# Reordering of Vector-engine work in the pair slot: LayerNorm statistics, the output scale and their semaphore counts

A Trainium2 kernel in raw Bass, reviewed for correctness before it was run.

## The reference

~~~python
import numpy as np
import jax
import jax.numpy as jnp
def _softmax(x, axis=-1):
    return jax.nn.softmax(x, axis=axis)
def _gelu(x):
    return jax.nn.gelu(x, approximate=True)
def _silu(x):
    return jax.nn.silu(x)
def _sigmoid(x):
    return jax.nn.sigmoid(x)
def _layernorm(x, axis=-1, eps=1e-05):
    m = jnp.mean(x, axis=axis, keepdims=True)
    v = jnp.var(x, axis=axis, keepdims=True)
    return (x - m) / jnp.sqrt(v + eps)
def _scatter_add(tgt, idx, src, axis=0):
    return tgt.at[idx].add(src)
def _segment_sum(src, seg, n):
    return jax.ops.segment_sum(src, seg, n)
kernel_name = 'mk_xattn_ffn_d1_seqx_r8_e0f634'
def setup_inputs(seed: int=0):
    np.random.seed(seed)
    _w = jnp.asarray
    def _rec_inputs():
        import jax
        import jax.numpy as jnp
        _rk = jax.random.key(seed)
        x = -0.0002928 + 1 * jax.random.normal(jax.random.fold_in(_rk, 1), (128, 64, 128), jnp.float32)
        _lenS = 64 - jax.random.randint(jax.random.fold_in(_rk, 7), (128,), 0, max(1, 64 // 4) + 1, jnp.int32)
        _lenS2 = 64 - jax.random.randint(jax.random.fold_in(_rk, 8), (128,), 0, max(1, 64 // 4) + 1, jnp.int32)
        _ctx_1024P = jax.random.normal(jax.random.fold_in(_rk, 11), (128, 16, 128), jnp.float32)
        _ctx_1024c = jax.random.dirichlet(jax.random.fold_in(_rk, 511), 0.3 * jnp.ones((16,), jnp.float32), (128, 64))
        _ctx_1024t = jnp.einsum('bsk,bkd->bsd', _ctx_1024c, _ctx_1024P)
        _ctx_1024t = _ctx_1024t * jax.lax.rsqrt(jnp.mean(jnp.square(_ctx_1024t)) + 1e-12) * 0.953939
        ctx_1024 = -1.39393e-06 + 0.999914 * (_ctx_1024t + 0.3 * jax.random.normal(jax.random.fold_in(_rk, 611), (128, 64, 128), jnp.float32))
        _validS = jnp.arange(64)[None, :] < _lenS[:, None]
        _validS2 = jnp.arange(64)[None, :] < _lenS2[:, None]
        _causal = jnp.tril(jnp.ones((64, 64), dtype=bool))
        mask_BxS2_bf0 = jnp.logical_not(jnp.ones((128, 64), dtype=bool))
        return (x, ctx_1024, mask_BxS2_bf0)
    x, ctx_1024, mask_BxS2_bf0 = _rec_inputs()
    def _L0_xattn_setup():
        import jax, jax.numpy as jnp
        import numpy as np
        DIM = 128
        HEADS = 16
        DIM_HEAD = 64
        INNER = HEADS * DIM_HEAD
        B, N = (2, 256)
        SCALE = DIM_HEAD ** (-0.5)
        key = jax.random.key(seed)
        ks = jax.random.split(key, 9)
        s_in = 1.0 / np.sqrt(DIM)
        s_inner = 1.0 / np.sqrt(INNER)
        return {'q': jax.random.normal(ks[0], (B, N, DIM), jnp.float32), 'k': jax.random.normal(ks[1], (B, N, DIM), jnp.float32), 'v': jax.random.normal(ks[2], (B, N, DIM), jnp.float32), 'Wq': jax.random.normal(ks[3], (DIM, INNER), jnp.float32) * s_in, 'Wk': jax.random.normal(ks[4], (DIM, INNER), jnp.float32) * s_in, 'Wv': jax.random.normal(ks[5], (DIM, INNER), jnp.float32) * s_in, 'Wo': jax.random.normal(ks[6], (INNER, DIM), jnp.float32) * s_inner, 'bo': jax.random.normal(ks[7], (DIM,), jnp.float32) * s_inner, 'mask': jnp.zeros((B, N), dtype=bool)}
    _L0_xattn_all = _L0_xattn_setup()
    _L0_xattn_in = {k: v for k, v in _L0_xattn_all.items() if k in ('Wq', 'Wk', 'Wv', 'Wo', 'bo')}
    del _L0_xattn_all
    def _L0_ffn_setup():
        import jax, jax.numpy as jnp
        import numpy as np
        HIDDEN = 128
        INNER = 512
        def _weight_quant(w):
            scale = 1.0 / jnp.clip(jnp.mean(jnp.abs(w)), 1e-05)
            wq = jnp.clip(jnp.round(w * scale), -1.0, 1.0) / scale
            return w + jax.lax.stop_gradient(wq - w)
        def _act_quant(x):
            scale = 127.0 / jnp.clip(jnp.max(jnp.abs(x), axis=-1, keepdims=True), 1e-05)
            xq = jnp.clip(jnp.round(x * scale), -128.0, 127.0) / scale
            return x + jax.lax.stop_gradient(xq - x)
        def _bitlinear(x, w):
            return jnp.einsum('bsi,oi->bso', _act_quant(x), _weight_quant(w))
        key = jax.random.key(seed)
        k0, k1, k2, k3 = jax.random.split(key, 4)
        x = jax.random.normal(k0, (4, 256, HIDDEN), dtype=jnp.float32)
        w_gate = jax.random.normal(k1, (INNER, HIDDEN), dtype=jnp.float32) / np.sqrt(HIDDEN)
        w_up = jax.random.normal(k2, (INNER, HIDDEN), dtype=jnp.float32) / np.sqrt(HIDDEN)
        w_down = jax.random.normal(k3, (HIDDEN, INNER), dtype=jnp.float32) / np.sqrt(INNER)
        return {'x': x, 'w_gate': w_gate, 'w_up': w_up, 'w_down': w_down}
    _L0_ffn_all = _L0_ffn_setup()
    _L0_ffn_in = {k: v for k, v in _L0_ffn_all.items() if k in ('w_gate', 'w_up', 'w_down')}
    del _L0_ffn_all
    return {'x': x, 'ctx_1024': ctx_1024, 'mask_BxS2_bf0': mask_BxS2_bf0, 'L0_xattn_Wq': _L0_xattn_in['Wq'], 'L0_xattn_Wk': _L0_xattn_in['Wk'], 'L0_xattn_Wv': _L0_xattn_in['Wv'], 'L0_xattn_Wo': _L0_xattn_in['Wo'], 'L0_xattn_bo': _L0_xattn_in['bo'], 'L0_ffn_w_gate': _L0_ffn_in['w_gate'], 'L0_ffn_w_up': _L0_ffn_in['w_up'], 'L0_ffn_w_down': _L0_ffn_in['w_down']}
def reference(x, ctx_1024, mask_BxS2_bf0, L0_xattn_Wq, L0_xattn_Wk, L0_xattn_Wv, L0_xattn_Wo, L0_xattn_bo, L0_ffn_w_gate, L0_ffn_w_up, L0_ffn_w_down):
    import jax
    import jax.numpy as jnp
    def _L0_xattn_ref(q, k, v, Wq, Wk, Wv, Wo, bo, mask):
        import jax, jax.numpy as jnp
        import numpy as np
        DIM = 128
        HEADS = 16
        DIM_HEAD = 64
        INNER = HEADS * DIM_HEAD
        B, N = (2, 256)
        SCALE = DIM_HEAD ** (-0.5)
        b, n, _ = q.shape
        h, d = (HEADS, DIM_HEAD)
        def split_heads(x):
            return x.reshape(b, n, h, d).transpose(0, 2, 1, 3)
        qh = split_heads(q @ Wq)
        kh = split_heads(k @ Wk)
        vh = split_heads(v @ Wv)
        dots = jnp.einsum('bhid,bhjd->bhij', qh, kh) * SCALE
        mask_value = -jnp.finfo(dots.dtype).max
        dots = jnp.where(mask[:, None, None, :], mask_value, dots)
        causal = jnp.triu(jnp.ones((n, n), dtype=bool), k=1)
        dots = jnp.where(causal[None, None, :, :], mask_value, dots)
        attn = jax.nn.softmax(dots, axis=-1)
        out = jnp.einsum('bhij,bhjd->bhid', attn, vh)
        out = out.transpose(0, 2, 1, 3).reshape(b, n, h * d)
        return out @ Wo + bo
    def _L0_ffn_ref(x, w_gate, w_up, w_down):
        import jax, jax.numpy as jnp
        import numpy as np
        HIDDEN = 128
        INNER = 512
        def _weight_quant(w):
            scale = 1.0 / jnp.clip(jnp.mean(jnp.abs(w)), 1e-05)
            wq = jnp.clip(jnp.round(w * scale), -1.0, 1.0) / scale
            return w + jax.lax.stop_gradient(wq - w)
        def _act_quant(x):
            scale = 127.0 / jnp.clip(jnp.max(jnp.abs(x), axis=-1, keepdims=True), 1e-05)
            xq = jnp.clip(jnp.round(x * scale), -128.0, 127.0) / scale
            return x + jax.lax.stop_gradient(xq - x)
        def _bitlinear(x, w):
            return jnp.einsum('bsi,oi->bso', _act_quant(x), _weight_quant(w))
        gate = jax.nn.silu(_bitlinear(x, w_gate))
        up = _bitlinear(x, w_up)
        return _bitlinear(gate * up, w_down)
    x = x + _L0_xattn_ref(_layernorm(x, axis=-1), ctx_1024, ctx_1024, L0_xattn_Wq, L0_xattn_Wk, L0_xattn_Wv, L0_xattn_Wo, L0_xattn_bo, mask_BxS2_bf0)
    x = x + _L0_ffn_ref(_layernorm(x, axis=-1), L0_ffn_w_gate, L0_ffn_w_up, L0_ffn_w_down)
    return x
_drawn_inputs = setup_inputs
def setup_inputs(seed=0):
    import zlib
    import numpy as np
    out = dict(_drawn_inputs(seed))
    spreads = {}
    factors = {}
    for name, (base, spread) in spreads.items():
        noise = np.random.default_rng([zlib.crc32(name.encode()), seed]).standard_normal(out[name].shape)
        drawn = base * np.exp(spread * noise) if base else spread * noise
        out[name] = jnp.asarray(drawn.astype(out[name].dtype))
    for name, factor in factors.items():
        out[name] = (out[name] * factor).astype(out[name].dtype)
    return out
~~~

## The kernel before

This version passed the check below.

~~~python
import math
from contextlib import ExitStack
import numpy as np
import concourse.bass as bass
from concourse import mybir
F32 = mybir.dt.float32
F32R = mybir.dt.float32r
BF16 = mybir.dt.bfloat16
U8 = mybir.dt.uint8
ALU = mybir.AluOpType
ACT = mybir.ActivationFunctionType
AX = mybir.AxisListType.X
P = 128
FLT_MAX = float(np.finfo(np.float32).max)
ROUND = 1.5 * 2.0**23
EPS_LN = 1e-5
EPS_Q = 1e-5
QMAX = 127.0
def build(nc, x, ctx, mask, wq, wk, wv, wo, bo, w_gate, w_up, w_down, ident, causal, chooser, out):
    B, S, D = x.shape
    INNER = wq.shape[1]
    DH = 64
    H = INNER // DH
    HP = H // 2
    F = w_gate.shape[0]
    FB = F // P
    PAIRS = B * S // P
    GP = 4
    GROUPS = PAIRS // GP
    BODY = 2 * GP
    BODIES = PAIRS // BODY
    BANK = 512
    SCALE = DH ** -0.5
    assert D == P and 2 * S == P and H == 16 and PAIRS % BODY == 0 and F == BANK
    tok = lambda a: a.rearrange("b s d -> (b s) d").rearrange("(g q p) d -> g p q d", q=GP, p=P)
    x_g, ctx_g, out_g = tok(x), tok(ctx), tok(out)
    with ExitStack() as es:
        sb = lambda name, shape, dt=F32: es.enter_context(nc.sbuf_tensor(name, shape, dt))
        sem = lambda name: es.enter_context(nc.semaphore(name))
        ps = lambda name, n: es.enter_context(nc.psum_tensor(name, [P, n * BANK], F32))
        ps_s = ps("ps_s", 2)
        ps_kv = ps("ps_kv", 2)
        ps_a = ps("ps_a", 1)
        ps_b = ps("ps_b", 1)
        ps_g = ps("ps_g", 1)
        ps_u = ps("ps_u", 1)
        id_sb = sb("id_sb", [P, P])
        causal_sb = sb("causal_sb", [P, S])
        bo_sb = sb("bo_sb", [P, D])
        m_hi = sb("m_hi", [P, 2, HP, D], F32R)
        m_lo = sb("m_lo", [P, 2, HP, D], F32R)
        n_sb = sb("n_sb", [P, 2, HP, D])
        wg_t = sb("wg_t", [P, F], BF16)
        wu_t = sb("wu_t", [P, F], BF16)
        wd_t = sb("wd_t", [P, FB, D], BF16)
        ws = sb("ws", [P, 3])
        ws_rec = sb("ws_rec", [P, 3])
        ws_half = sb("ws_half", [P, 1])
        neg_half = sb("neg_half", [P, 1])
        neg_round = sb("neg_round", [P, 1])
        bias_sb = sb("bias_sb", [P, PAIRS, S])
        ctx_in = [sb(f"ctx_in{i}", [P, GP, D]) for i in range(2)]
        x_in = [sb(f"x_in{i}", [P, GP, D]) for i in range(2)]
        x_res = [sb(f"x_res{i}", [P, GP, D]) for i in range(2)]
        xn = [sb(f"xn{i}", [P, GP, D]) for i in range(2)]
        ctx_t = [sb(f"ctx_t{i}", [P, GP * P]) for i in range(2)]
        xn_t = [sb(f"xn_t{i}", [P, GP * P]) for i in range(2)]
        ct_hi = sb("ct_hi", [P, GP * P], F32R)
        ct_lo = sb("ct_lo", [P, GP * P], F32R)
        kp = [sb(f"kp{i}", [P, H, GP * P]) for i in range(2)]
        x1 = [sb(f"x1_{i}", [P, GP, D]) for i in range(2)]
        vp = [sb(f"vp{i}", [P, 2, HP, D]) for i in range(2)]
        prob = [sb(f"prob{i}", [P, H, S]) for i in range(2)]
        prob_t = sb("prob_t", [P, HP, P])
        row_max = [sb(f"row_max{i}", [P, H]) for i in range(2)]
        row_sum = sb("row_sum", [P, H])
        row_rec = [sb(f"row_rec{i}", [P, H]) for i in range(2)]
        st1, mv1, ve1, rs1 = sb("st1", [P, 6]), sb("mv1", [P, 2]), sb("ve1", [P, 1]), sb("rs1", [P, 1])
        st2, mv2, ve2, rs2 = sb("st2", [P, 6]), sb("mv2", [P, 2]), sb("ve2", [P, 1]), sb("rs2", [P, 1])
        xn2 = sb("xn2", [P, D])
        xq = sb("xq", [P, D])
        xq_t = sb("xq_t", [P, P], BF16)
        amax2, clip2, qs2 = sb("amax2", [P, 1]), sb("clip2", [P, 1]), sb("qs2", [P, 1])
        g_half = sb("g_half", [P, 4])
        h_scale = sb("h_scale", [P, 4])
        o_scale = sb("o_scale", [P, 4])
        tanh_sb = sb("tanh_sb", [P, F])
        gated = sb("gated", [P, F])
        hid = sb("hid", [P, F])
        hid_q = sb("hid_q", [P, F])
        hid_t = sb("hid_t", [P, FB, P], BF16)
        amax3, clip3, rec3, qs3 = (sb(n, [P, 1]) for n in ("amax3", "clip3", "rec3", "qs3"))
        scratch = kp[1][:, :, :].rearrange("p a b -> p (a b)")
        cut = lambda i, n=1024: scratch[:, i * 1024:i * 1024 + n]
        w_raw = [cut(0), cut(1), cut(2)]
        w_t = [cut(3 + i).rearrange("p (a d) -> p a d", d=D) for i in range(3)]
        wo_sb = cut(6).rearrange("p (a d) -> p a d", d=D)
        f_raw = kp[0][:, :, :].rearrange("p a b -> p (a b)")[:, 0:3 * F].rearrange("p (w f) -> p w f", w=3)
        tern = [hid, hid_q, gated]
        ones_sb = xn2
        f_sum = row_sum
        mask_u8 = sb("mask_u8", [2, PAIRS * S], U8)
        mask_bf = sb("mask_bf", [2, PAIRS * S], BF16)
        choose_f = sb("choose_f", [2, P])
        choose = sb("choose", [2, P], BF16)
        wqkv_in, wo_in, ffn_in, id_in, mask_in, small_in = (sem(n) for n in (
            "wqkv_in", "wo_in", "ffn_in", "id_in", "mask_in", "small_in"))
        ctx_loaded = [sem(f"ctx_loaded{i}") for i in range(2)]
        x_loaded = [sem(f"x_loaded{i}") for i in range(2)]
        xres_loaded = [sem(f"xres_loaded{i}") for i in range(2)]
        stored = [sem(f"stored{i}") for i in range(2)]
        const_set, absum_done, mean_ready, mean_done, tern_step = (sem(n) for n in (
            "const_set", "absum_done", "mean_ready", "mean_done", "tern_step"))
        wt_ready, wt_act, wt_dve, tern_t, tern_evac = (sem(n) for n in (
            "wt_ready", "wt_act", "wt_dve", "tern_t", "tern_evac"))
        m_ready, m_hi_done, m_lo_done, n_ready, n_done = (sem(n) for n in (
            "m_ready", "m_hi_done", "m_lo_done", "n_ready", "n_done"))
        mask_step, maskrow_ready, bias_done = sem("mask_step"), sem("maskrow_ready"), sem("bias_done")
        ctxt_ready, xnt_ready, k_ready, v_ready, scores_ready = (sem(n) for n in (
            "ctxt_ready", "xnt_ready", "k_ready", "v_ready", "scores_ready"))
        pt_ready, attn_ready, xqt_ready, gate_ready, up_ready, ht_ready, down_ready = (sem(n) for n in (
            "pt_ready", "attn_ready", "xqt_ready", "gate_ready", "up_ready", "ht_ready", "down_ready"))
        ctxt_evac, xnt_evac, k_evac, v_evac, pt_evac, xqt_evac, ht_evac, exp_done, tanh_done = (sem(n) for n in (
            "ctxt_evac", "xnt_evac", "k_evac", "v_evac", "pt_evac", "xqt_evac", "ht_evac", "exp_done", "tanh_done"))
        ctlo_ready, biased, max_done, sum_step, ln1_step, xn_ready = (sem(n) for n in (
            "ctlo_ready", "biased", "max_done", "sum_step", "ln1_step", "xn_ready"))
        x1_done, ln2_step, xq_ready, h_step, hq_ready, x2_done = (sem(n) for n in (
            "x1_done", "ln2_step", "xq_ready", "h_step", "hq_ready", "x2_done"))
        shifted, normed, rstd1_done, rstd2_done, xres_ready = (sem(n) for n in (
            "shifted", "normed", "rstd1_done", "rstd2_done", "xres_ready"))
        LN1_STEPS, LN2_STEPS, H_STEPS = 3, 9, 7
        def live(it, c, back=0):
            return not isinstance(it, int) or 0 <= BODY * it + c - back < PAIRS
        def group_ahead(it, c, n):
            return not isinstance(it, int) or 2 * it + c // GP + n < GROUPS
        def slots(eng, slot, tail):
            for c in range(BODY):
                slot(0, c)
            with eng.Fori(1, BODIES - 1) as it:
                for c in range(BODY):
                    slot(it, c)
            for c in range(BODY + tail):
                slot(BODIES - 1, c)
        block = es.enter_context(nc.Block())
        @block.sync
        def _(sp):
            sp.dma_start(id_sb[:], ident).then_inc(id_in, 16)
            for w, dst in zip((wq, wk, wv), w_raw):
                sp.dma_start(dst, w).then_inc(wqkv_in, 16)
            for w, t in enumerate((w_gate, w_up)):
                sp.dma_start(f_raw[:, w, :].rearrange("p (a d) -> p a d", d=D),
                             t.rearrange("(a p) d -> p a d", p=P)).then_inc(ffn_in, 16)
            sp.dma_start(f_raw[:, 2, :], w_down).then_inc(ffn_in, 16)
            sp.dma_start(wo_sb, wo.rearrange("(a p) e -> p a e", p=P)).then_inc(wo_in, 16)
            for g in range(2):
                sp.dma_start(x_in[g][:], x_g[g]).then_inc(x_loaded[g], 16)
                sp.dma_start(ctx_in[g][:], ctx_g[g]).then_inc(ctx_loaded[g], 16)
            sp.dma_start(mask_u8[:, :].rearrange("b (p j) -> b p j", j=S),
                         mask.rearrange("(p b) j -> b p j", b=2)).then_inc(mask_in, 16)
            sp.dma_start(causal_sb[:], causal).then_inc(small_in, 16)
            sp.dma_start(choose_f[:], chooser).then_inc(small_in, 16)
            sp.dma_start(bo_sb[:], bo.rearrange("(o d) -> o d", o=1).broadcast_to([P, D])).then_inc(small_in, 16)
            sp.dma_start(x_res[0][:], x_g[0]).then_inc(xres_loaded[0], 16)
            def group(it, par):
                g = 2 * it + par
                dyn = lambda v, k: v[g + k] if isinstance(it, int) else v[bass.ds(g + k, 1)].rearrange(
                    "o p q d -> (o p) q d")
                if group_ahead(it, par * GP, 2):
                    sp.wait_ge(xn_ready, GP * g + GP)
                    sp.dma_start(x_in[par][:], dyn(x_g, 2)).then_inc(x_loaded[par], 16)
                    sp.wait_ge(ctxt_ready, g + 1)
                    sp.dma_start(ctx_in[par][:], dyn(ctx_g, 2)).then_inc(ctx_loaded[par], 16)
                if group_ahead(it, par * GP, 1):
                    if not isinstance(it, int) or g:
                        sp.wait_ge(x1_done, GP * g)
                    sp.dma_start(x_res[1 - par][:], dyn(x_g, 1)).then_inc(xres_loaded[1 - par], 16)
                if not isinstance(it, int) or g:
                    sp.wait_ge(x2_done, GP * g)
                    sp.dma_start(dyn(out_g, -1), x1[1 - par][:]).then_inc(stored[1 - par], 16)
            for par in range(2):
                group(0, par)
            with sp.Fori(1, BODIES - 1) as it:
                for par in range(2):
                    group(it, par)
            for par in range(2):
                group(BODIES - 1, par)
            sp.wait_ge(x2_done, PAIRS)
            sp.dma_start(out_g[GROUPS - 1], x1[1][:]).then_inc(stored[1], 16)
            for i in range(2):
                sp.wait_ge(stored[i], 16 * BODIES)
        @block.tensor
        def _(pe):
            mm = nc.tensor.matmul
            banks = [ps_s[:, 0:BANK], ps_s[:, BANK:], ps_kv[:, 0:BANK], ps_kv[:, BANK:],
                     ps_a[:, :], ps_b[:, :], ps_g[:, :], ps_u[:, :]]
            pe.wait_ge(id_in, 16)
            pe.wait_ge(wqkv_in, 48)
            for w in range(3):
                for half in range(2):
                    for k in range(4):
                        a = 4 * half + k
                        t = nc.tensor.transpose(banks[2 * w + half][:, k * P:(k + 1) * P],
                                                w_raw[w][:, a * P:(a + 1) * P], id_sb[:])
                    t.then_inc(wt_ready, 1)
            pe.wait_ge(absum_done, 3)
            pe.wait_ge(const_set, 3)
            mm(ps_g[:, 0:3], ones_sb[:], f_sum[:, 0:3], start=True, stop=True).then_inc(mean_ready, 1)
            for w in range(3):
                pe.wait_ge(tern_step, 3 * w + 3)
                if w == 0:
                    pe.wait_ge(mean_done, 1)
                if w == 2:
                    pe.wait_ge(tern_evac, 1)
                dst = (ps_g, ps_u, ps_g)[w]
                for k in range(4):
                    t = nc.tensor.transpose(dst[:, k * P:(k + 1) * P], tern[w][:, k * P:(k + 1) * P], id_sb[:])
                t.then_inc(tern_t, 1)
            pe.wait_ge(wt_act, 3)
            pe.wait_ge(wt_dve, 3)
            for par in range(2):
                r = slice(DH * par, DH * par + DH)
                for half in range(2):
                    for k in range(4):
                        a = 4 * half + k
                        t = mm(banks[2 * par + half][:, k * P:(k + 1) * P], w_t[1][r, a, :], w_t[0][r, a, :],
                               start=True, stop=True)
                    t.then_inc(m_ready, 1)
            pe.wait_ge(wo_in, 16)
            pe.wait_ge(tern_evac, 3)
            for par in range(2):
                r = slice(DH * par, DH * par + DH)
                for half in range(2):
                    for k in range(4):
                        a = 4 * half + k
                        t = mm(banks[4 + 2 * par + half][:, k * P:(k + 1) * P], w_t[2][r, a, :], wo_sb[r, a, :],
                               start=True, stop=True)
                    t.then_inc(n_ready, 1)
            pe.wait_ge(mask_step, 2)
            for k in range(8):
                if k < 4:
                    pe.wait_ge(m_lo_done, k + 1)
                else:
                    pe.wait_ge(n_done, k - 3)
                mm(banks[k], choose[:], mask_bf[:, k * BANK:(k + 1) * BANK],
                   start=True, stop=True).then_inc(maskrow_ready, 1)
            def transpose_group(par, first):
                for src, dst, done in ((ctx_in, ps_b, ctxt_ready), (xn, ps_a, xnt_ready)):
                    if src is xn:
                        pe.wait_ge(xn_ready, first[0])
                        if first[1] is not None:
                            pe.wait_ge(x1_done, first[1])
                    for k in range(GP):
                        t = nc.tensor.transpose(dst[:, k * P:(k + 1) * P], src[par][:, k, :], id_sb[:])
                    t.then_inc(done, 1)
            def k_unit(h, bank):
                dst = ps_kv[:, bank * BANK:(bank + 1) * BANK]
                hi, lo = m_hi[:, h % 2, h // 2, :], m_lo[:, h % 2, h // 2, :]
                mm(dst, hi, ct_hi[:], start=True, stop=False)
                mm(dst, hi, ct_lo[:], start=False, stop=False)
                mm(dst, lo, ct_hi[:], start=False, stop=True).then_inc(k_ready, 1)
            pe.wait_ge(bias_done, 8)
            pe.wait_ge(ctx_loaded[0], 16)
            transpose_group(0, (GP, None))
            pe.wait_ge(ctxt_evac, 2)
            pe.wait_ge(ctlo_ready, 1)
            for h in range(H):
                if h >= 2:
                    pe.wait_ge(k_evac, h - 1)
                k_unit(h, h % 2)
            def slot(it, c):
                s = BODY * it + c
                g, q, par = 2 * it + c // GP, c % GP, c // GP % 2
                if live(it, c) and q == 0 and group_ahead(it, c, 1):
                    pe.wait_ge(ctx_loaded[1 - par], 16 * (it + par + 1))
                    if live(it, c, 3):
                        pe.wait_ge(ht_evac, s - 2)
                    transpose_group(1 - par, (GP * g + 2 * GP, s - 1 if live(it, c, 2) else None))
                if live(it, c):
                    if q == 0:
                        pe.wait_ge(k_evac, 16 * g + 16)
                        pe.wait_ge(xnt_evac, g + 1)
                    if live(it, c, 1):
                        pe.wait_ge(biased, s)
                    for half in range(2):
                        for b in range(2):
                            cols = slice(q * P + b * S, q * P + b * S + S)
                            t = mm(ps_s[b * S:(b + 1) * S, half * BANK:(half + 1) * BANK], xn_t[par][:, cols],
                                   kp[par][:, half * 8:half * 8 + 8, cols], start=True, stop=True)
                    t.then_inc(scores_ready, 1)
                if live(it, c, 3):
                    pe.wait_ge(ht_evac, s - 2)
                    for k in range(FB):
                        t = mm(ps_g[:, 0:D], hid_t[:, k, :], wd_t[:, k, :], start=(k == 0), stop=(k == FB - 1))
                    t.then_inc(down_ready, 1)
                if live(it, c, 2):
                    if q == 0 and live(it, c) and group_ahead(it, c, 1):
                        pe.wait_ge(ctxt_evac, 2 * g + 4)
                    pe.wait_ge(xq_ready, s - 1)
                    nc.tensor.transpose(ps_b[:, 0:P], xq[:], id_sb[:]).then_inc(xqt_ready, 1)
                if live(it, c, 1):
                    pe.wait_ge(normed, s)
                    if q == 0 and live(it, c) and group_ahead(it, c, 1):
                        pe.wait_ge(xnt_evac, g + 2)
                    if live(it, c, 2):
                        pe.wait_ge(x1_done, s - 1)
                    for half, dst in enumerate((ps_a, ps_b)):
                        if half and live(it, c, 2):
                            pe.wait_ge(xqt_evac, s - 1)
                        for k in range(4):
                            a = 4 * half + k
                            t = nc.tensor.transpose(
                                dst[:, k * P:(k + 1) * P],
                                prob[(c - 1) % 2][:, 2 * a:2 * a + 2, :].rearrange("p h j -> p (h j)"), id_sb[:])
                        t.then_inc(pt_ready, 1)
                if live(it, c):
                    for u in range(4):
                        b, half = u // 2, u % 2
                        if u >= 2:
                            pe.wait_ge(v_evac, 4 * s + u - 1)
                        elif isinstance(it, int) and s > PAIRS - GP:
                            pe.wait_ge(v_evac, 4 * s + u - 1)
                        else:
                            pe.wait_ge(k_evac, 16 + 4 * s + u - 1)
                        for h2 in range(2):
                            t = mm(ps_kv[h2 * S:(h2 + 1) * S, (u % 2) * BANK:(u % 2 + 1) * BANK],
                                   ctx_t[par][:, q * P + b * S:q * P + b * S + S],
                                   n_sb[:, h2, 4 * half:4 * half + 4, :].rearrange("p a e -> p (a e)"),
                                   start=True, stop=True)
                        t.then_inc(v_ready, 1)
                if live(it, c, 2):
                    pe.wait_ge(xqt_evac, s - 1)
                    if live(it, c, 3):
                        pe.wait_ge(x2_done, s - 2)
                    mm(ps_g[:, :], xq_t[:], wg_t[:], start=True, stop=True).then_inc(gate_ready, 1)
                    mm(ps_u[:, :], xq_t[:], wu_t[:], start=True, stop=True).then_inc(up_ready, 1)
                if live(it, c, 1):
                    pe.wait_ge(pt_evac, 2 * s)
                    pe.wait_ge(v_evac, 4 * s)
                    for a in range(HP):
                        for b in range(2):
                            t = mm(ps_a[b * S:(b + 1) * S, 0:D], prob_t[:, a, b * S:(b + 1) * S],
                                   vp[(c - 1) % 2][:, b, a, :], start=(a == 0), stop=(a == HP - 1))
                    t.then_inc(attn_ready, 1)
                if live(it, c) and group_ahead(it, c, 1):
                    if q == 0:
                        pe.wait_ge(ctlo_ready, g + 2)
                    for u in range(4):
                        if u < 2:
                            pe.wait_ge(v_evac, 4 * s + 3 + u)
                        else:
                            pe.wait_ge(k_evac, 16 + 4 * s + u - 1)
                        k_unit(4 * q + u, u % 2)
                if live(it, c, 2):
                    pe.wait_ge(hq_ready, s - 1)
                    for k in range(FB):
                        t = nc.tensor.transpose(ps_b[:, k * P:(k + 1) * P], hid_q[:, k * P:(k + 1) * P], id_sb[:])
                    t.then_inc(ht_ready, 1)
            slots(pe, slot, 4 - 1)
        @block.scalar
        def _(act):
            copy = lambda dst, src, **kw: nc.scalar.activation(dst, src, ACT.Copy, **kw)
            banks = [ps_s[:, 0:BANK], ps_s[:, BANK:], ps_kv[:, 0:BANK], ps_kv[:, BANK:],
                     ps_a[:, :], ps_b[:, :], ps_g[:, :], ps_u[:, :]]
            flat = lambda t: t.rearrange("p a d -> p (a d)")
            for w in range(3):
                act.wait_ge(wt_ready, 2 * w + 1)
                copy(flat(w_t[w][:, 0:4, :]), banks[2 * w]).then_inc(wt_act, 1)
            for w, dst in enumerate((wg_t[:, :], wu_t[:, :], flat(wd_t[:, :, :]))):
                act.wait_ge(tern_t, w + 1)
                copy(dst, (ps_g, ps_u, ps_g)[w][:, :]).then_inc(tern_evac, 1)
            for k in range(4):
                act.wait_ge(m_ready, k + 1)
                copy(flat(m_hi[:, k // 2, 4 * (k % 2):4 * (k % 2) + 4, :]), banks[k], scale=SCALE).then_inc(m_hi_done, 1)
            for k in range(4):
                act.wait_ge(n_ready, k + 1)
                copy(flat(n_sb[:, k // 2, 4 * (k % 2):4 * (k % 2) + 4, :]), banks[4 + k]).then_inc(n_done, 1)
            def take_group(par, g):
                act.wait_ge(ctxt_ready, g + 1)
                copy(ctx_t[par][:], ps_b[:, :]).then_inc(ctxt_evac, 1)
                copy(ct_hi[:], ps_b[:, :]).then_inc(ctxt_evac, 1)
                act.wait_ge(xnt_ready, g + 1)
                copy(xn_t[par][:], ps_a[:, :]).then_inc(xnt_evac, 1)
            def take_k(par, h, n, bank):
                act.wait_ge(k_ready, n)
                copy(kp[par][:, h, :], ps_kv[:, bank * BANK:(bank + 1) * BANK]).then_inc(k_evac, 1)
            take_group(0, 0)
            for h in range(H):
                take_k(0, h, h + 1, h % 2)
            def slot(it, c):
                s = BODY * it + c
                g, q, par = 2 * it + c // GP, c % GP, c // GP % 2
                if live(it, c) and q == 0 and group_ahead(it, c, 1):
                    take_group(1 - par, g + 1)
                if live(it, c, 2):
                    act.wait_ge(xqt_ready, s - 1)
                    nc.scalar.activation(xq_t[:], ps_b[:, 0:P], ACT.Identity, bias=neg_round[:]).then_inc(xqt_evac, 1)
                if live(it, c, 1):
                    for half, src in enumerate((ps_a, ps_b)):
                        act.wait_ge(pt_ready, 2 * s - 1 + half)
                        copy(flat(prob_t[:, 4 * half:4 * half + 4, :]), src[:, :]).then_inc(pt_evac, 1)
                if live(it, c):
                    for u in range(4):
                        b, half = u // 2, u % 2
                        act.wait_ge(v_ready, 4 * s + u + 1)
                        copy(flat(vp[c % 2][:, b, 4 * half:4 * half + 4, :]),
                             ps_kv[:, (u % 2) * BANK:(u % 2 + 1) * BANK]).then_inc(v_evac, 1)
                    act.wait_ge(shifted, s + 1)
                    nc.scalar.activation(prob[c % 2][:], prob[c % 2][:], ACT.Exp).then_inc(exp_done, 1)
                if live(it, c, 2):
                    act.wait_ge(gate_ready, s - 1)
                    act.wait_ge(ln2_step, LN2_STEPS * (s - 1))
                    nc.scalar.activation(tanh_sb[:], ps_g[:, :], ACT.Tanh,
                                         scale=g_half[:, (c - 2) % 4:(c - 2) % 4 + 1]).then_inc(tanh_done, 1)
                if live(it, c) and group_ahead(it, c, 1):
                    for u in range(4):
                        take_k(1 - par, 4 * q + u, 16 + 4 * s + u + 1, u % 2)
                if live(it, c, 2):
                    act.wait_ge(ht_ready, s - 1)
                    nc.scalar.activation(flat(hid_t[:, :, :]), ps_b[:, :], ACT.Identity,
                                         bias=neg_round[:]).then_inc(ht_evac, 1)
            slots(act, slot, 3)
        @block.vector
        def _(dve):
            v = nc.vector
            v.memset(ones_sb[:], 1.0).then_inc(const_set, 1)
            v.memset(neg_half[:], -0.5).then_inc(const_set, 1)
            v.memset(neg_round[:], -ROUND).then_inc(const_set, 1)
            dve.wait_ge(ffn_in, 48)
            for w in range(3):
                v.tensor_reduce(f_sum[:, w:w + 1], f_raw[:, w, :], AX, ALU.add,
                                apply_absolute_value=True).then_inc(absum_done, 1)
            banks = [ps_s[:, 0:BANK], ps_s[:, BANK:], ps_kv[:, 0:BANK], ps_kv[:, BANK:],
                     ps_a[:, :], ps_b[:, :], ps_g[:, :], ps_u[:, :]]
            flat = lambda t: t.rearrange("p a d -> p (a d)")
            for w in range(3):
                dve.wait_ge(wt_ready, 2 * w + 2)
                v.tensor_copy(flat(w_t[w][:, 4:8, :]), banks[2 * w + 1]).then_inc(wt_dve, 1)
            dve.wait_ge(mean_ready, 1)
            v.tensor_scalar(ws[:], ps_g[:, 0:3], 1.0 / (F * D), EPS_Q, ALU.mult, ALU.max).then_inc(mean_done, 1)
            dve.wait_ge(mean_done, 1)
            v.reciprocal(ws_rec[:], ws[:]).then_inc(mean_done, 1)
            v.tensor_scalar(ws_half[:], ws[:, 0:1], 0.5, None, ALU.mult).then_inc(mean_done, 1)
            dve.wait_ge(mean_done, 3)
            for w in range(3):
                v.tensor_scalar(tern[w][:], f_raw[:, w, :], ws_rec[:, w:w + 1], ROUND,
                                ALU.mult, ALU.add).then_inc(tern_step, 1)
                dve.wait_ge(tern_step, 3 * w + 1)
                v.tensor_scalar(tern[w][:], tern[w][:], ROUND, 1.0, ALU.subtract, ALU.min).then_inc(tern_step, 1)
                dve.wait_ge(tern_step, 3 * w + 2)
                v.tensor_scalar(tern[w][:], tern[w][:], -1.0, None, ALU.max).then_inc(tern_step, 1)
            dve.wait_ge(mask_in, 16)
            dve.wait_ge(small_in, 48)
            v.tensor_copy(mask_bf[:], mask_u8[:]).then_inc(mask_step, 1)
            v.tensor_copy(choose[:], choose_f[:]).then_inc(mask_step, 1)
            for k in range(4):
                dve.wait_ge(m_hi_done, k + 1)
                v.scalar_tensor_tensor(flat(m_lo[:, k // 2, 4 * (k % 2):4 * (k % 2) + 4, :]), banks[k], SCALE,
                                       flat(m_hi[:, k // 2, 4 * (k % 2):4 * (k % 2) + 4, :]).bitcast(F32),
                                       ALU.mult, ALU.subtract).then_inc(m_lo_done, 1)
            def ln1_stats(par, q, t, first):
                if first is not None:
                    dve.wait_ge(x_loaded[par], first)
                v.bn_stats(st1[:], x_in[par][:, q, :]).then_inc(ln1_step, 1)
                dve.wait_ge(ln1_step, LN1_STEPS * t + 1)
                dve.wait_ge(const_set, 3)
                v.bn_aggr(mv1[:], st1[:]).then_inc(ln1_step, 1)
                dve.wait_ge(ln1_step, LN1_STEPS * t + 2)
                v.tensor_scalar(ve1[:], mv1[:, 1:2], EPS_LN, None, ALU.add).then_inc(ln1_step, 1)
            def ln1_apply(par, q, t):
                dve.wait_ge(rstd1_done, t + 1)
                v.tensor_scalar(xn[par][:, q, :], x_in[par][:, q, :], mv1[:, 0:1], rs1[:],
                                ALU.subtract, ALU.mult).then_inc(xn_ready, 1)
            def split_ctx(par, g):
                dve.wait_ge(ctxt_evac, 2 * g + 2)
                v.tensor_tensor(ct_lo[:], ctx_t[par][:], ct_hi[:].bitcast(F32), ALU.subtract).then_inc(ctlo_ready, 1)
            for t in range(GP):
                ln1_stats(0, t, t, 16 if t == 0 else None)
                ln1_apply(0, t, t)
            for k in range(8):
                dve.wait_ge(maskrow_ready, k + 1)
                n = BANK // S
                v.scalar_tensor_tensor(bias_sb[:, k * n:(k + 1) * n, :],
                                       banks[k].rearrange("p (n j) -> p n j", j=S), -FLT_MAX,
                                       causal_sb[:].rearrange("p (o j) -> p o j", o=1).broadcast_to([P, n, S]),
                                       ALU.mult, ALU.min).then_inc(bias_done, 1)
            split_ctx(0, 0)
            for t in range(GP, 2 * GP):
                ln1_stats(1, t - GP, t, 16 if t == GP else None)
                ln1_apply(1, t - GP, t)
            def slot(it, c):
                s = BODY * it + c
                g, q, par = 2 * it + c // GP, c % GP, c // GP % 2
                if live(it, c):
                    dve.wait_ge(scores_ready, s + 1)
                    pair_bias = bias_sb[:, s:s + 1, :] if isinstance(it, int) else bias_sb[:, bass.ds(s, 1), :]
                    v.tensor_tensor(prob[c % 2][:], ps_s[:, :].rearrange("p (h j) -> p h j", j=S),
                                    pair_bias.broadcast_to([P, H, S]), ALU.add).then_inc(biased, 1)
                    dve.wait_ge(biased, s + 1)
                    v.tensor_reduce(row_max[c % 2][:], prob[c % 2][:], AX, ALU.max).then_inc(max_done, 1)
                if live(it, c, 3):
                    dve.wait_ge(down_ready, s - 2)
                    d = (c - 3) % BODY
                    o = x1[d // GP][:, d % GP, :]
                    v.scalar_tensor_tensor(o, ps_g[:, 0:D], o_scale[:, d % 4:d % 4 + 1], o,
                                           ALU.mult, ALU.add).then_inc(x2_done, 1)
                if live(it, c) and q == 0 and group_ahead(it, c, 1):
                    split_ctx(1 - par, g + 1)
                if live(it, c) and group_ahead(it, c, 2):
                    ln1_stats(par, q, s + BODY, 16 * (it + 2) if q == 0 else None)
                if live(it, c):
                    dve.wait_ge(exp_done, s + 1)
                    v.tensor_reduce(row_sum[:], prob[c % 2][:], AX, ALU.add).then_inc(sum_step, 1)
                    dve.wait_ge(sum_step, 2 * s + 1)
                    v.reciprocal(row_rec[c % 2][:], row_sum[:]).then_inc(sum_step, 1)
                if live(it, c) and group_ahead(it, c, 2):
                    ln1_apply(par, q, s + BODY)
                if live(it, c, 2):
                    k = (c - 2) % 4
                    n = H_STEPS * (s - 2)
                    dve.wait_ge(tanh_done, s - 1)
                    v.scalar_tensor_tensor(gated[:], tanh_sb[:], 1.0, ps_g[:, :], ALU.add, ALU.mult).then_inc(h_step, 1)
                    dve.wait_ge(h_step, n + 1)
                    dve.wait_ge(up_ready, s - 1)
                    v.tensor_tensor(hid[:], gated[:], ps_u[:, :], ALU.mult).then_inc(h_step, 1)
                    dve.wait_ge(h_step, n + 2)
                    v.tensor_reduce(amax3[:], hid[:], AX, ALU.max, apply_absolute_value=True).then_inc(h_step, 1)
                    dve.wait_ge(h_step, n + 3)
                    v.tensor_scalar(clip3[:], amax3[:], h_scale[:, k:k + 1], EPS_Q, ALU.mult, ALU.max).then_inc(h_step, 1)
                    dve.wait_ge(h_step, n + 4)
                    v.reciprocal(rec3[:], clip3[:]).then_inc(h_step, 1)
                    v.tensor_scalar(o_scale[:, k:k + 1], clip3[:], ws[:, 2:3], 1.0 / QMAX,
                                    ALU.mult, ALU.mult).then_inc(h_step, 1)
                    dve.wait_ge(h_step, n + 5)
                    v.tensor_scalar(qs3[:], rec3[:], h_scale[:, k:k + 1], QMAX, ALU.mult, ALU.mult).then_inc(h_step, 1)
                    dve.wait_ge(h_step, n + 7)
                    v.tensor_scalar(hid_q[:], hid[:], qs3[:], ROUND, ALU.mult, ALU.add).then_inc(hq_ready, 1)
                if live(it, c, 1):
                    d = (c - 1) % BODY
                    k = d % 4
                    n = LN2_STEPS * (s - 1)
                    x1_d = x1[d // GP][:, k, :]
                    if k == 0:
                        if isinstance(it, int):
                            gd = (s - 1) // GP
                            dve.wait_ge(xres_ready, gd + 1)
                            if gd >= 2:
                                dve.wait_ge(stored[gd % 2], 16 * (gd // 2))
                        else:
                            dve.wait_ge(xres_ready, 2 * it + d // GP + 1)
                            dve.wait_ge(stored[d // GP], 16 * it)
                    dve.wait_ge(attn_ready, s)
                    v.tensor_tensor(x1_d, ps_a[:, 0:D], x_res[d // GP][:, k, :], ALU.add).then_inc(x1_done, 1)
                    dve.wait_ge(x1_done, s)
                    v.bn_stats(st2[:], x1_d).then_inc(ln2_step, 1)
                    dve.wait_ge(ln2_step, n + 1)
                    dve.wait_ge(const_set, 3)
                    v.bn_aggr(mv2[:], st2[:]).then_inc(ln2_step, 1)
                    dve.wait_ge(ln2_step, n + 2)
                    v.tensor_scalar(ve2[:], mv2[:, 1:2], EPS_LN, None, ALU.add).then_inc(ln2_step, 1)
                    dve.wait_ge(rstd2_done, s)
                    v.tensor_scalar(xn2[:], x1_d, mv2[:, 0:1], rs2[:], ALU.subtract, ALU.mult).then_inc(ln2_step, 1)
                    dve.wait_ge(ln2_step, n + 4)
                    v.tensor_reduce(amax2[:], xn2[:], AX, ALU.max, apply_absolute_value=True).then_inc(ln2_step, 1)
                    dve.wait_ge(ln2_step, n + 5)
                    v.tensor_scalar(clip2[:], amax2[:], EPS_Q, 1.0 / QMAX, ALU.max, ALU.mult).then_inc(ln2_step, 1)
                    dve.wait_ge(ln2_step, n + 6)
                    v.reciprocal(qs2[:], clip2[:]).then_inc(ln2_step, 1)
                    v.tensor_scalar(g_half[:, k:k + 1], clip2[:], ws_half[:], None, ALU.mult).then_inc(ln2_step, 1)
                    dve.wait_ge(ln2_step, n + 7)
                    if live(it, c, 2):
                        dve.wait_ge(xqt_ready, s - 1)
                    v.tensor_scalar(xq[:], xn2[:], qs2[:], ROUND, ALU.mult, ALU.add).then_inc(xq_ready, 1)
                    dve.wait_ge(ln2_step, n + 8)
                    v.tensor_scalar(h_scale[:, k:k + 1], g_half[:, k:k + 1], clip2[:], ws[:, 1:2],
                                    ALU.mult, ALU.mult).then_inc(ln2_step, 1)
            slots(dve, slot, 3)
        @block.gpsimd
        def _(pool):
            p = nc.gpsimd
            def rstd(dst, src, done):
                p.tensor_tensor(dst[:], src[:], neg_half[:], ALU.pow).then_inc(done, 1)
            def residual(par, g, loaded):
                pool.wait_ge(xres_loaded[par], loaded)
                p.tensor_tensor(x_res[par][:], x_res[par][:],
                                bo_sb[:].rearrange("p (o d) -> p o d", o=1).broadcast_to([P, GP, D]),
                                ALU.add).then_inc(xres_ready, 1)
            pool.wait_ge(const_set, 3)
            for t in range(2 * GP):
                pool.wait_ge(ln1_step, LN1_STEPS * (t + 1))
                rstd(rs1, ve1, rstd1_done)
            pool.wait_ge(small_in, 48)
            def slot(it, c):
                s = BODY * it + c
                q, par = c % GP, c // GP % 2
                rows = lambda t: t[:].rearrange("p (h o) -> p h o", o=1).broadcast_to([P, H, S])
                if live(it, c) and q == 0:
                    residual(par, 2 * it + par, 16 * (it + 1))
                if live(it, c):
                    pool.wait_ge(max_done, s + 1)
                    p.tensor_tensor(prob[c % 2][:], prob[c % 2][:], rows(row_max[c % 2]),
                                    ALU.subtract).then_inc(shifted, 1)
                if live(it, c) and group_ahead(it, c, 2):
                    pool.wait_ge(ln1_step, LN1_STEPS * (s + BODY + 1))
                    rstd(rs1, ve1, rstd1_done)
                if live(it, c):
                    pool.wait_ge(sum_step, 2 * s + 2)
                    p.tensor_tensor(prob[c % 2][:], prob[c % 2][:], rows(row_rec[c % 2]),
                                    ALU.mult).then_inc(normed, 1)
                if live(it, c, 1):
                    pool.wait_ge(ln2_step, LN2_STEPS * (s - 1) + 3)
                    rstd(rs2, ve2, rstd2_done)
            slots(pool, slot, 3)
_INS = ["x", "ctx_1024", "mask_BxS2_bf0", "L0_xattn_Wq", "L0_xattn_Wk", "L0_xattn_Wv", "L0_xattn_Wo",
        "L0_xattn_bo", "L0_ffn_w_gate", "L0_ffn_w_up", "L0_ffn_w_down"]
def kernel(**inputs):
    import concourse.bacc as bacc
    from concourse.bass_utils import run_bass_kernel_spmd
    nc = bacc.Bacc("TRN2", target_bir_lowering=False, num_devices=1)
    arrays, args = {}, []
    for name in _INS:
        a = np.ascontiguousarray(inputs[name])
        arrays[f"in_{name}"] = a.view(np.uint8) if a.dtype == np.bool_ else a
    S = inputs["x"].shape[1]
    i, j = np.arange(P)[:, None] % S, np.arange(S)[None, :]
    arrays["c_ident"] = np.eye(P, dtype=np.float32)
    arrays["c_causal"] = np.where(j > i, -FLT_MAX, 0.0).astype(np.float32)
    arrays["c_chooser"] = (np.arange(P)[None, :] // S == np.arange(2)[:, None]).astype(np.float32)
    for name, a in arrays.items():
        args.append(nc.dram_tensor(name, a.shape, mybir.dt.from_np(a.dtype), kind="ExternalInput").ap())
    out = nc.dram_tensor("out", inputs["x"].shape, F32, kind="ExternalOutput").ap()
    build(nc, *args, out)
    r = run_bass_kernel_spmd(nc, [arrays], core_ids=[0])
    return r.results[0]["out"]
~~~

## The change

The change fills the stalls that Vector has while it waits for its own short results. The first LayerNorm is split into `ln1_stats` and `ln1_aggregate`, so that the softmax row sum runs between `bn_stats` and `bn_aggr`. The `o_scale` product leaves the hidden-quantisation chain, where it delayed `hid_q`, and runs between `bn_stats` and `bn_aggr` of the second LayerNorm. The `const_set` waits before `bn_aggr` are dropped, and the reader of `o_scale` gains its own `h_step` wait.

~~~diff
--- before.py
+++ after.py
@@ -460,10 +460,9 @@
             def ln1_stats(par, q, t, first):
                 if first is not None:
                     dve.wait_ge(x_loaded[par], first)
                 v.bn_stats(st1[:], x_in[par][:, q, :]).then_inc(ln1_step, 1)
-                dve.wait_ge(ln1_step, LN1_STEPS * t + 1)
-                dve.wait_ge(const_set, 3)
+            def ln1_aggregate(t):
                 v.bn_aggr(mv1[:], st1[:]).then_inc(ln1_step, 1)
                 dve.wait_ge(ln1_step, LN1_STEPS * t + 2)
                 v.tensor_scalar(ve1[:], mv1[:, 1:2], EPS_LN, None, ALU.add).then_inc(ln1_step, 1)
             def ln1_apply(par, q, t):
@@ -474,8 +473,10 @@
                 dve.wait_ge(ctxt_evac, 2 * g + 2)
                 v.tensor_tensor(ct_lo[:], ctx_t[par][:], ct_hi[:].bitcast(F32), ALU.subtract).then_inc(ctlo_ready, 1)
             for t in range(GP):
                 ln1_stats(0, t, t, 16 if t == 0 else None)
+                dve.wait_ge(ln1_step, LN1_STEPS * t + 1)
+                ln1_aggregate(t)
                 ln1_apply(0, t, t)
             for k in range(8):
                 dve.wait_ge(maskrow_ready, k + 1)
                 n = BANK // S
@@ -485,8 +486,10 @@
                                        ALU.mult, ALU.min).then_inc(bias_done, 1)
             split_ctx(0, 0)
             for t in range(GP, 2 * GP):
                 ln1_stats(1, t - GP, t, 16 if t == GP else None)
+                dve.wait_ge(ln1_step, LN1_STEPS * t + 1)
+                ln1_aggregate(t)
                 ln1_apply(1, t - GP, t)
             def slot(it, c):
                 s = BODY * it + c
                 g, q, par = 2 * it + c // GP, c % GP, c // GP % 2
@@ -497,8 +500,9 @@
                                     pair_bias.broadcast_to([P, H, S]), ALU.add).then_inc(biased, 1)
                     dve.wait_ge(biased, s + 1)
                     v.tensor_reduce(row_max[c % 2][:], prob[c % 2][:], AX, ALU.max).then_inc(max_done, 1)
                 if live(it, c, 3):
+                    dve.wait_ge(h_step, H_STEPS * (s - 2))
                     dve.wait_ge(down_ready, s - 2)
                     d = (c - 3) % BODY
                     o = x1[d // GP][:, d % GP, :]
                     v.scalar_tensor_tensor(o, ps_g[:, 0:D], o_scale[:, d % 4:d % 4 + 1], o,
@@ -506,11 +510,14 @@
                 if live(it, c) and q == 0 and group_ahead(it, c, 1):
                     split_ctx(1 - par, g + 1)
                 if live(it, c) and group_ahead(it, c, 2):
                     ln1_stats(par, q, s + BODY, 16 * (it + 2) if q == 0 else None)
+                    dve.wait_ge(ln1_step, LN1_STEPS * (s + BODY) + 1)
                 if live(it, c):
                     dve.wait_ge(exp_done, s + 1)
                     v.tensor_reduce(row_sum[:], prob[c % 2][:], AX, ALU.add).then_inc(sum_step, 1)
+                    if group_ahead(it, c, 2):
+                        ln1_aggregate(s + BODY)
                     dve.wait_ge(sum_step, 2 * s + 1)
                     v.reciprocal(row_rec[c % 2][:], row_sum[:]).then_inc(sum_step, 1)
                 if live(it, c) and group_ahead(it, c, 2):
                     ln1_apply(par, q, s + BODY)
@@ -527,13 +534,11 @@
                     dve.wait_ge(h_step, n + 3)
                     v.tensor_scalar(clip3[:], amax3[:], h_scale[:, k:k + 1], EPS_Q, ALU.mult, ALU.max).then_inc(h_step, 1)
                     dve.wait_ge(h_step, n + 4)
                     v.reciprocal(rec3[:], clip3[:]).then_inc(h_step, 1)
-                    v.tensor_scalar(o_scale[:, k:k + 1], clip3[:], ws[:, 2:3], 1.0 / QMAX,
-                                    ALU.mult, ALU.mult).then_inc(h_step, 1)
                     dve.wait_ge(h_step, n + 5)
                     v.tensor_scalar(qs3[:], rec3[:], h_scale[:, k:k + 1], QMAX, ALU.mult, ALU.mult).then_inc(h_step, 1)
-                    dve.wait_ge(h_step, n + 7)
+                    dve.wait_ge(h_step, n + 6)
                     v.tensor_scalar(hid_q[:], hid[:], qs3[:], ROUND, ALU.mult, ALU.add).then_inc(hq_ready, 1)
                 if live(it, c, 1):
                     d = (c - 1) % BODY
                     k = d % 4
@@ -552,9 +557,13 @@
                     v.tensor_tensor(x1_d, ps_a[:, 0:D], x_res[d // GP][:, k, :], ALU.add).then_inc(x1_done, 1)
                     dve.wait_ge(x1_done, s)
                     v.bn_stats(st2[:], x1_d).then_inc(ln2_step, 1)
                     dve.wait_ge(ln2_step, n + 1)
-                    dve.wait_ge(const_set, 3)
+                if live(it, c, 2):
+                    k2 = (c - 2) % 4
+                    v.tensor_scalar(o_scale[:, k2:k2 + 1], clip3[:], ws[:, 2:3], 1.0 / QMAX,
+                                    ALU.mult, ALU.mult).then_inc(h_step, 1)
+                if live(it, c, 1):
                     v.bn_aggr(mv2[:], st2[:]).then_inc(ln2_step, 1)
                     dve.wait_ge(ln2_step, n + 2)
                     v.tensor_scalar(ve2[:], mv2[:, 1:2], EPS_LN, None, ALU.add).then_inc(ln2_step, 1)
                     dve.wait_ge(rstd2_done, s)
~~~

## The check

The check is the build for the chip, then a run in the instruction-level simulator with its race detector on. The run must end, and the outputs must be finite and agree with the reference within bounds. The ways it can end:

A. it passes
B. a data race: two accesses to the same memory (SBUF, PSUM or DRAM) that nothing orders, a PSUM bank conflict among them
C. a semaphore race: a wait that different increments can meet, or an increment or clear that is not ordered with a wait and can change what the wait sees
D. deadlock or hang: instructions wait on each other for ever, whether the build finds the cycle, the simulator stops, or the run times out
E. NaN or inf turns up in an output or on the way
F. wrong values: finite, but they differ from the reference by more than the check allows
G. a read of memory that was never written or still holds another tile's data, or an access out of bounds
H. the build refuses the kernel: no space, an operand or instruction that the hardware rules do not allow, or a check of the builder such as low-precision accumulation
I. the chip stops the program with an error

## The review, before the run

**`h_step` counts.** Each pair still adds seven, but the order is now `gated` 1, `hid` 2, `amax3` 3, `clip3` 4, `rec3` 5, `qs3` 6, `o_scale` 7. `hid_q` needs `qs3`, the sixth, and the wait is now `n + 6`. At slot s, `n = 7(s-2)` counts pairs 0..s-3. The last of their `o_scale` writes was issued in slot s-1, ahead of this chain on the same in-order engine. So `n + 1` can be met only by the current `gated`. Vector is the only engine that increments or waits on `h_step`.

**`o_scale`, write to read.** The old order was implied by `hq_ready`, `ht_ready`, `ht_evac` and `down_ready`. `hq_ready` now fires before `o_scale` is written, so that chain no longer covers it. The new `dve.wait_ge(h_step, H_STEPS * (s - 2))` does: pair s-3 completes at 7(s-2). The write for pair s-3 is in slot s-1, at column (c-1-2)%4 = (c-3)%4. The reader uses `d % 4` with d = (c-3)%8, which is the same column. A column is reused four pairs later, long after its read.

**`clip3` held longer.** `o_scale` reads it late in slot s. The next write to it is in slot s+1, after waits above 7(s-1), which include that `o_scale`. Safe.

**Edges of the pipeline.**
- At s=1 the second LayerNorm is live and `o_scale` is not, so `bn_aggr` follows its `ln2_step` wait directly.
- At s=64 both are live.
- At s=65 only `o_scale` is live, and it still raises `h_step` to 448.
- At s=66 the reader waits for 7·64 = 448.
- The second `live(it, c, 1)` block reuses `n`, `k` and `x1_d`; the block between assigns only `k2`, so nothing is clobbered.

**First LayerNorm.** Steps per t remain `bn_stats`, `bn_aggr`, `ve1`. Both prologue loops and the slot keep the `LN1_STEPS * t + 1` wait before `bn_aggr`. The aggregate call sits under `live` and `group_ahead(it, c, 2)`, the same condition as the statistics and the apply. `row_sum` to `row_rec` still has `sum_step, 2 * s + 1`. Reuse of `st1` and `ve1` is closed by the unchanged `rstd1_done` wait in `ln1_apply`, and reuse of `mv1` and `rs1`, which `ln1_apply` reads after that wait, by the next `ln1_step` waits of Vector and Pool.

**Deadlock.** `ve1` now comes after `exp_done`. Pool's order is shift(s), rstd1, normalise(s). The exponential needs only the shift, which precedes rstd1, so Pool is not stuck ahead of it. `sum_step` 2s+2 follows `ve1` on Vector, in the order in which Pool consumes them. `xn_ready` keeps its place in the slot, so the transposes and the `x_in` reloads see the same order.

**Dropped `const_set` waits.** This place deserves the least trust, because the old waits look deliberate. The Trainium skill's "VectorE: DVE Perf Modes" says a same-engine read after write needs a semaphore. For `bn_aggr` that is the `ln1_step` or `ln2_step` wait, which remains everywhere. `const_set` covers only the three memsets. `ones_sb` aliases `xn2`, but PE waits for `const_set` before its matmul and Vector waits for `mean_ready`, which orders both the memset and PE's read before `xn2` is rewritten. Pool waits for `const_set` itself before it reads `neg_half`. ACT gets `neg_round` through PE's `xqt_ready`.

**PSUM.** No PSUM access moves relative to its semaphores. `gated` finishes with `ps_g` at step 1 and `hid` with `ps_u` at step 2, both before `hq_ready`. The down, gate and up matmuls keep their `ht_evac` and `x2_done` waits.

**Build and numerics.** There are no new tiles, shapes or dtypes, and every formula is the same. The one added dynamic wait value per slot is the existing `n` expression; register pressure is a small risk.

A 92%, B 2%, C 1.5%, D 1%, E 0.5%, F 1%, G 0.5%, H 1%, I 0.5%.
Forecast: A.

## The result

The version passed the check.

## An earlier try

An earlier version of this change failed with a data race:

~~~text
RaceCondition: Single-core race (core 0)
READ(o_scale) without proper synchronization with prior op WRITE(o_scale) which is DVE instruction #1842, but this READ is only synchronized with DVE instructions through #1841.
Prior Instruction I-5265 : DVE TensorScalarPtr out=[dt.float32@o_scale_set+3:[[4, 128], [1, 1]]] in=[dt.float32@clip3_set:[[1, 128], [1, 1]], dt.float32@ws_set+2:[[3, 128], [1, 1]], 0.007874015748031496] op0=AluOpType.mult reverse0=False op1=AluOpType.mult reverse1=False apply_transpose=False is_tensor_scalar_addr=False is_scalar_tensor_tensor=False is_tensor_tensor_scan=False negate_second_output=False  update:S[h_step]++1
Current Instruction I-5267 : DVE TensorScalarPtr wait:S[down_ready]>=64 out=[dt.float32@x1_1_set+384:[[512, 128], [1, 128]]] in=[dt.float32@ps_g_set:[[512, 128], [1, 128]], dt.float32@o_scale_set+3:[[4, 128], [1, 1]], dt.float32@x1_1_set+384:[[512, 128], [1, 128]]] op0=AluOpType.mult reverse0=False op1=AluOpType.add reverse1=False apply_transpose=False is_tensor_scalar_addr=False is_scalar_tensor_tensor=True is_tensor_tensor_scan=False negate_second_output=False  update:S[x2_done]++1
~~~

From that version to this one:

~~~diff
--- before.py
+++ after.py
@@ -501,6 +501,7 @@
                     dve.wait_ge(biased, s + 1)
                     v.tensor_reduce(row_max[c % 2][:], prob[c % 2][:], AX, ALU.max).then_inc(max_done, 1)
                 if live(it, c, 3):
+                    dve.wait_ge(h_step, H_STEPS * (s - 2))
                     dve.wait_ge(down_ready, s - 2)
                     d = (c - 3) % BODY
                     o = x1[d // GP][:, d % GP, :]
~~~

## Which parts matter

Each of these was run through the same check:

- the change without its part at lines 489 to 501 (from `ln1_apply(1, t - GP, t)`) of the kernel before: deadlocked ("DeadlockException: Deadlock detected! / simulate(): machine quiescent with 40 timeline(s) still parked — deadlock: /   core 0 I-2514: parked on SemWait { wait: SyncWait { sync_type: semaphore, id: 133, ant_name: Some("xnt_ready"), wait_mode: sem_ge_imm, wait_value: Some(2), wait_reg: None }, receive_overhead_ns: 8 }")
- the change without its part at lines 531 to 556 (from `v.tensor_scalar(o_scale[:, k:k + 1], clip3[:], ws[:, 2:3], 1.0 / QMAX,`) of the kernel before: passed the check

## Why

**`o_scale`, the riskiest place.** Before the change, `hid_q` waited for `n + 7`, which counted `o_scale`. The chain `hq_ready`, `ht_ready`, `ht_evac`, `down_ready` therefore carried that write to its reader. Now `hid_q` waits for `n + 6` and `o_scale` is issued after it, so that chain now vouches as far as `hid_q` and not for `o_scale`.

The earlier try shows this exactly. The write is DVE instruction #1842, and the read is synchronised only through #1841.

The trip can be counted out. The read waits for `down_ready` at 64, so `s - 2 = 64` and s = 66. With c = 10, d = 7, so the target is `x1[1]`, row 3, and column 3 of `o_scale`. The error prints both addresses: `x1_1_set+384` and `o_scale_set+3`.

In slot 65 the second LayerNorm is no longer live, so `o_scale` is Vector's last instruction there. In slots up to 64 `o_scale` is followed by `bn_aggr` and `dve.wait_ge(ln2_step, n + 2)`. A wait on that later Vector instruction covers the write too. This explains why no earlier trip was reported, but it is inferred from the code and from the detector's instruction counts.

The line that closes the gap is `dve.wait_ge(h_step, H_STEPS * (s - 2))`. In slot 66 it asks for 7·64 = 448, which needs all seven steps of all 64 pairs, the last `o_scale` among them. It stands ahead of the current slot's hidden chain, so no later increment can stand in for the missing one. From the earlier try to this version it is the only line added.

**Splitting `ln1_stats`.** Every caller now has to call `ln1_aggregate` itself. One run left out lines 489 to 501, which hold the call in the second prologue loop as well as the `h_step` wait, and it deadlocked. The counts point to the prologue call:
- After the first loop `ln1_step` is 12, and one `bn_stats` makes it 13.
- Pool waits for `LN1_STEPS * (t + 1)` = 15 at t = 4.
- Vector, still in its prologue, waits in `ln1_apply` for `rstd1_done` at 5.
- `xn_ready` stays at 4, while PE in slot 0 needs 8 before it transposes `xn`.
- ACT, in `take_group(1, 1)` of slot 0, waits for `xnt_ready` at 2, which is the parked wait printed.

The missing `h_step` wait cannot be the cause, because Vector never reaches its slots.

**`ve1` behind `exp_done`.** Pool's code order is shift, rstd1, normalise. Vector's is `row_sum`, `bn_aggr`, `ve1`, the `row_rec` reciprocal, `ln1_apply`. Of Pool's work in the same slot, the exponential needs only the shift, which Pool issues before it waits for `ve1`, so no cycle closes. Had Pool waited for `ve1` before the shift of the same slot, Pool and Vector would have waited for each other through ACT (not run).

**`row_sum` and `clip3`.** The reciprocal keeps `dve.wait_ge(sum_step, 2 * s + 1)` after the inserted aggregate. `clip3` is rewritten only after `h_step` waits above 7(s-1) in the next slot, and those include the delayed `o_scale`.

**The dropped `const_set` waits.** They cover three memsets, none of which `bn_aggr` reads, and the `ln1_step` and `ln2_step` waits remain. The passing run includes both removals.

**What is not settled.** The run without lines 531 to 556 also passed. The later `o_scale` is therefore not needed for correctness, and nothing shown measures what it gains. The earlier try is the final text without the `h_step` wait, so it serves as the run that leaves that line out alone.

## On a chip

The simulator pass shows that its race detector found no unordered access, but no hardware run or timing is shown. The Trainium skill's "VectorE: DVE Perf Modes" reports that a `[P,1]` statistic from `tensor_reduce` used as the next Vector instruction's scalar operand was read stale on trn2 when no semaphore stood between, so explicit waits like the one on `h_step` matter for Vector feeding itself. Whether the slot-66 read without that wait would ever be stale on silicon, with the PE work between, rests on nothing shown.

## The review in hindsight

The forecast was right. The deciding step was that "`hq_ready` now fires before `o_scale` is written, so that chain no longer covers it", followed by the count for the new wait. The earlier try failed at just that link. The edge list also reached the right trip: at s=65 only `o_scale` is live, and at s=66 the reader waits for 448.

Two real flaws remain. The least trust went to the dropped `const_set` waits, which guard nothing that `bn_aggr` reads, while the `o_scale` hand-over was where the change depended on one added line. The review also did not separate the trips that need the new wait from those that the later `ln2_step` waits already cover. Reading what follows `o_scale` in slot 64 and in slot 65 would have suggested, by the same inference as above, that only the last read hangs on it.

## What to carry to other kernels

When a write moves behind the instruction whose semaphore used to vouch for it, follow that semaphore to every reader and ask what now covers the write, even when writer and reader share an engine. Check the drain trips on their own, because waits of a neighbouring stage can cover the write in the steady state and vanish when that stage stops. When a helper is split in two, confirm that every caller, prologue loops included, makes both calls, since one omitted set of increments can stop the other engines far from the omission.
